# A change to a kernel

A Trainium2 kernel in Tile for eight cores. Each change is traced through the code before it is run; then its result is given, and at the end why.

## The inputs

From the reference program:

~~~python
kernel_name = 'mk_adaln_d1_jaxref_r4_1d2b17'
~~~

The reference program's inputs, by name, type and shape, before any split over the cores:

~~~text
L0_attn_x: bfloat16 [4, 512, 1024]
L0_attn_wq: bfloat16 [1024, 4096]
L0_attn_wk: bfloat16 [1024, 1024]
L0_attn_wv: bfloat16 [1024, 1024]
L0_attn_wo: bfloat16 [4096, 1024]
L0_ffn_gate_w: bfloat16 [8, 1024]
L0_ffn_lora_A: bfloat16 [8, 64, 1024]
L0_ffn_lora_B: bfloat16 [8, 1024, 64]
L0_c: bfloat16 [4, 1024]
L0_wmod: bfloat16 [1024, 6144]
~~~

## The kernel

This version passes the check below.

~~~python
import math
import ml_dtypes
import numpy as np
from concourse import bass, mybir
from concourse.libnrt import PhysicalAddress, get_dma_mask_from_physical, logical_to_physical_core_id
BF = mybir.dt.bfloat16
F32 = mybir.dt.float32
ALU = mybir.AluOpType
AF = mybir.ActivationFunctionType
AX = mybir.AxisListType
P = 128
S = 512
D = 1024
NEG = -1.0e30
def input_shard_spec():
    ab = ("core_a", "core_b")
    allc = ("core_a", "core_b", "hbm")
    return {
        "L0_attn_x": (ab, None, None),
        "L0_attn_wq": (None, "hbm"),
        "L0_attn_wk": (None, "hbm"),
        "L0_attn_wv": (None, "hbm"),
        "L0_attn_wo": ("hbm", None),
        "L0_c": (None, allc),
        "L0_wmod": (allc, None),
    }
def _tables():
    d = np.arange(P)
    inv = 10000.0 ** (-(d % 64).astype(np.float64) / 64.0)
    ang = np.arange(S)[None, :].astype(np.float64) * inv[:, None]
    cos = np.cos(ang)
    sin = np.sin(ang) * np.where(d < 64, 1.0, -1.0)[:, None]
    cs = np.concatenate([cos, sin], axis=1).astype(ml_dtypes.bfloat16)
    q = np.arange(P)[:, None]
    k = np.arange(P)[None, :]
    tail = np.where(k > q, 0.0, NEG)
    diag = np.where(k <= q, 0.0, NEG)
    mask = np.concatenate([tail, np.zeros((P, P)), diag], axis=1).astype(np.float32)
    ident = np.eye(P).astype(ml_dtypes.bfloat16)
    return cs, mask, ident
def kernel(tc, ins, outs):
    nc = tc.nc
    x_d, wq_d, wk_d, wv_d, wo_d = (ins["L0_attn_" + k] for k in ("x", "wq", "wk", "wv", "wo"))
    gw_d, la_d, lb_d = ins["L0_ffn_gate_w"], ins["L0_ffn_lora_A"], ins["L0_ffn_lora_B"]
    c_d, wm_d = ins["L0_c"], ins["L0_wmod"]
    out_d = outs[0]
    cs_np, mask_np, id_np = _tables()
    cs_t = nc.inline_tensor(cs_np, name="tab_cs")
    mask_t = nc.inline_tensor(mask_np, name="tab_mask")
    id_t = nc.inline_tensor(id_np, name="tab_id")
    G = [nc.dram_tensor("gath%d" % i, [8 * P, n], BF, kind="Internal").ap() for i, n in enumerate((D, 512, 512))]
    pid = nc.partition_id()
    hv = pid % 2
    bv = pid // 2
    with (
        tc.sbuf_pool(name="const", bufs=1) as cp,
        tc.sbuf_pool(name="work", bufs=2) as wp,
        tc.psum_pool(name="ps", bufs=2) as pp,
        tc.manual_schedule(engines={mybir.EngineType.SP}),
    ):
        def ct(shape, dt, name, tag=None):
            return cp.tile(shape, dt, name=name, tag=tag or name)
        wm1 = ct([P, 2048], BF, "wm1", tag="gg")
        wm2 = ct([P, 4096], BF, "wm2", tag="lbt")
        xs = ct([P, 4, D], BF, "xs")
        wq = [ct([P, 8, 512], BF, "wq%d" % g) for g in range(4)]
        wkv = ct([P, 8, 1024], BF, "wkv")
        lat = ct([P, 8, 512], BF, "lat")
        gt = ct([P, 8, 8], BF, "gt")
        cT = ct([P, 4], BF, "cT")
        cs = ct([P, 2, S], BF, "cs")
        mask = ct([P, 384], F32, "mask")
        ident = ct([P, P], BF, "ident")
        hT = ct([P, 8, S], BF, "hT")
        QT = ct([P, 16, S], BF, "QT")
        KT = ct([P, 4, S], BF, "KT")
        V = ct([P, 4, 512], BF, "V")
        OT = [ct([P, 16, 2, P], BF, "OT0"), ct([P, 16, 2, P], BF, "OT1")]
        m1 = ct([P, 64], F32, "m1")
        mg1 = ct([P, 8, 64], F32, "mg1")
        m2 = ct([P, 128], F32, "m2")
        mg2 = ct([P, 8, 128], F32, "mg2")
        xn = ct([P, 4, D], BF, "xn")
        recv = [ct([P, D], BF, "recv0"), ct([P, D], BF, "recv1")]
        xo = ct([P, 2, D], BF, "xo")
        gwr = ct([8, D], BF, "gwr")
        groups = [list(range(8))]
        sync_dep = mybir.DependencyInfo(mybir.DependencyClass.Sync, mybir.DependencyReason.DATA)
        nc.sync.dma_start(out=cT[:], in_=c_d[:, :].rearrange("b k -> k b"))
        nc.sync.dma_start(out=wm1[:], in_=wm_d[:, 0:2048])
        for t in range(4):
            nc.sync.dma_start(out=xs[:, t, :], in_=x_d[0, t * P:(t + 1) * P, :])
        nc.scalar.dma_start(out=ident[:], in_=id_t[:])
        ones = ct([P, P], BF, "ones")
        nc.vector.memset(ones[:], 1.0)
        mhalf = ct([P, 1], F32, "mhalf")
        nc.vector.memset(mhalf[:], -0.5)
        with tc.collective(replica_groups=groups, shared_outs=[mg1[:], mg2[:], recv[0][:], recv[1][:], G[0], G[1], G[2]], sems=7) as cc:
            s_m1, s_m2, s_r0, s_r1, s_g0, s_g1, s_g2 = cc.sems
            e1 = wp.tile([P, 4], F32, name="e1")
            nc.scalar.activation(out=e1[:], in_=cT[:], func=AF.Exp, scale=-1.0)
            nc.vector.tensor_scalar(out=e1[:], in0=e1[:], scalar1=1.0, scalar2=None, op0=ALU.add)
            nc.vector.reciprocal(out=e1[:], in_=e1[:])
            sl = ct([P, 4], BF, "sl")
            nc.vector.tensor_tensor(out=sl[:], in0=e1[:], in1=cT[:], op=ALU.mult)
            def mod_part(w, nb, dst):
                ps = pp.tile([P, 512], F32, name="pm", tag="pt", bufs=2)
                for i in range(nb):
                    nc.tensor.matmul(ps[:, i * 4:i * 4 + 4], w[:, i * P:(i + 1) * P], sl[:], start=True, stop=True)
                nc.scalar.copy(out=dst[:], in_=ps[:, 0:4 * nb])
            def mod_sum(mg, nb, name):
                dst = ct([P, nb], F32, name)
                nc.vector.tensor_reduce(out=dst[:], in_=mg[:].rearrange("p r (c b) -> p c b r", b=4)[:, :, bass.ds(bv, 1), :],
                                        axis=AX.X, op=ALU.add)
                return dst
            mod_part(wm1, 16, m1)
            inc = cc.remote_dma_broadcast_einops(mg1[:], m1[:], remote_sem=s_m1, repeat="R p f -> S p R f")
            cc.wait_inc(s_m1, inc, acquire=[mg1[:]])
            trig = cc.last_trigger.ins.name
            def held(out, in_):
                d = nc.sync.dma_start(out=out, in_=in_)
                tc.add_manual_dep(d.ins, trig, sync_dep, reason="behind the broadcast")
            wq_v = wq_d[:, :].rearrange("(c p) n -> p c n", p=P)
            wk_v = wk_d[:, :].rearrange("(c p) n -> p c n", p=P)
            wv_v = wv_d[:, :].rearrange("(c p) n -> p c n", p=P)
            for hf in range(2):
                held(wq[0][:, 4 * hf:4 * hf + 4, :], wq_v[:, 4 * hf:4 * hf + 4, 0:512])
            held(cs[:], cs_t[:].rearrange("p (a s) -> p a s", a=2))
            held(wkv[:, :, 0:512], wk_v)
            held(mask[:], mask_t[:])
            held(wkv[:, :, 512:1024], wv_v)
            held(wq[1][:], wq_v[:, :, 512:1024])
            held(wm2[:], wm_d[:, 2048:6144])
            held(wq[2][:], wq_v[:, :, 1024:1536])
            lar = ct([P, 4, D], BF, "lar", tag="xs")
            lbr = ct([P, 8, 8, 64], BF, "lbr", tag="xn")
            def warm(n, w):
                ps = pp.tile([P, 512], F32, name="wps", tag="mm", bufs=2)
                for _ in range(n):
                    nc.tensor.matmul(ps[:], ones[:], w, start=True, stop=True)
            warm(9, wm1[:, 0:512])
            mv = ct([P, 4, 2], F32, "mv")
            rst = ct([P, 4], F32, "rst")
            nmr = ct([P, 4], F32, "nmr")
            tps = []
            for cc2 in range(4):
                ps = pp.tile([P, 1024], BF, name="tp", tag=("s", "s", "s", "o")[cc2], bufs=(3, 3, 3, 1)[cc2])
                tps.append(ps)
            for t in range(4):
                st = wp.tile([P, 2, 6], F32, name="bst", bufs=4)
                for hf in range(2):
                    nc.vector.bn_stats(out=st[:, hf, :], in_=xs[:, t, hf * 512:(hf + 1) * 512])
                nc.vector.bn_aggr(out=mv[:, t, :], in_=st[:])
                nc.vector.tensor_scalar(out=rst[:, t:t + 1], in0=mv[:, t, 1:2], scalar1=1e-5, scalar2=None, op0=ALU.add)
                nc.gpsimd.tensor_tensor(out=rst[:, t:t + 1], in0=rst[:, t:t + 1], in1=mhalf[:], op=ALU.pow)
                cut = 512 if t == 3 else 0
                if cut:
                    nc.vector.tensor_scalar(out=xn[:, t, 0:cut], in0=xs[:, t, 0:cut], scalar1=mv[:, t, 0:1], scalar2=rst[:, t:t + 1],
                                            op0=ALU.subtract, op1=ALU.mult)
                nc.vector.tensor_scalar(out=nmr[:, t:t + 1], in0=mv[:, t, 0:1], scalar1=rst[:, t:t + 1], scalar2=-1.0, op0=ALU.mult, op1=ALU.mult)
                nc.scalar.activation(out=xn[:, t, cut:D], in_=xs[:, t, cut:D], func=AF.Identity, bias=nmr[:, t:t + 1], scale=rst[:, t:t + 1])
                for c in range(8):
                    nc.tensor.transpose(tps[c // 2][:, (c % 2) * 512 + t * P:(c % 2) * 512 + (t + 1) * P], xn[:, t, c * P:(c + 1) * P], ident[:])
            msc = mod_sum(mg1, 16, "msc")
            nc.vector.tensor_scalar(out=msc[:, 8:16], in0=msc[:, 8:16], scalar1=1.0, scalar2=None, op0=ALU.add)
            for c in range(8):
                src = tps[c // 2][:, (c % 2) * 512:(c % 2 + 1) * 512]
                if c in (1, 4, 7):
                    nc.scalar.activation(out=hT[:, c, :], in_=src, func=AF.Identity, bias=msc[:, c:c + 1], scale=msc[:, 8 + c:9 + c])
                else:
                    nc.vector.tensor_scalar(out=hT[:, c, :], in0=src, scalar1=msc[:, 8 + c:9 + c], scalar2=msc[:, c:c + 1],
                                            op0=ALU.mult, op1=ALU.add)
            nc.sync.dma_start(out=lar[:], in_=la_d.rearrange("e r d -> (e r) d").rearrange("(t p) d -> p t d", p=P))
            for e in range(8):
                nc.sync.dma_start(out=lbr[:, :, e, :], in_=lb_d[e].rearrange("(p t) r -> p t r", p=P))
            held(wq[3][:], wq_v[:, :, 1536:2048])
            held(gwr[:], gw_d[:, :])
            for p in range(2):
                nc.sync.dma_start(out=xo[:, p, :], in_=x_d[0, bass.ds((hv + 2 * p) * P, P), :])
            def proj_head(w, col, dst):
                q1 = wp.tile([P, S], BF, name="q1", bufs=4)
                ps = pp.tile([P, 512], F32, name="mmp", tag="mm", bufs=2)
                for c in range(8):
                    nc.tensor.matmul(ps[:], w[:, c, col:col + P], hT[:, c, :], start=(c == 0), stop=(c == 7))
                    if c == 3:
                        yield 1.05
                nc.scalar.copy(out=q1[:], in_=ps[:])
                qa = wp.tile([P, S], BF, name="qa", bufs=3)
                qb = wp.tile([P, S], BF, name="qb", bufs=3)
                nc.vector.tensor_tensor(out=qa[:], in0=q1[:], in1=cs[:, 0, :], op=ALU.mult)
                nc.vector.tensor_tensor(out=qb[0:64, :], in0=q1[64:128, :], in1=cs[64:128, 1, :], op=ALU.mult)
                nc.vector.tensor_tensor(out=qb[64:128, :], in0=q1[0:64, :], in1=cs[0:64, 1, :], op=ALU.mult)
                nc.vector.tensor_tensor(out=dst, in0=qa[:], in1=qb[:], op=ALU.add)
                yield 1.05
            def proj_q(i):
                yield from proj_head(wq[i // 4], (i % 4) * P, QT[:, i, :])
            def proj_k(g):
                yield from proj_head(wkv, g * P, KT[:, g, :])
            def proj_v(t):
                ps = pp.tile([P, 512], F32, name="mmp", tag="mm", bufs=2)
                for c in range(8):
                    nc.tensor.matmul(ps[:], hT[:, c, t * P:(t + 1) * P], wkv[:, c, 512:1024], start=(c == 0), stop=(c == 7))
                    if c == 3:
                        yield 1.05
                nc.scalar.copy(out=V[:, t, :], in_=ps[:])
                yield 1.05
            scale = 1.0 / math.sqrt(128.0)
            def attn_a(g, t):
                nk = min(t + 1, 3)
                w = nk * P
                k0 = t + 1 - nk
                nm = wp.tile([P, 4], F32, name="nm", bufs=3)
                rs = wp.tile([P, 4], F32, name="rs", bufs=3)
                ex = wp.tile([P, 4, 384], BF, name="ex", bufs=3)
                dg = wp.tile([P, 4, P], BF, name="dg", bufs=3)
                for j in range(4):
                    ps = pp.tile([P, 512], F32, name="sp", tag="s", bufs=3)
                    nc.tensor.matmul(ps[:, 0:w], QT[:, 4 * g + j, t * P:(t + 1) * P], KT[:, g, k0 * P:(t + 1) * P], start=True, stop=True)
                    nc.vector.tensor_tensor_reduce(out=ps[:, 0:w], in0=ps[:, 0:w], in1=mask[:, 384 - w:384], scale=-scale, scalar=3.0e38,
                                                   op0=ALU.add, op1=ALU.min, accum_out=nm[:, j:j + 1])
                    nc.scalar.activation(out=ex[:, j, 0:w], in_=ps[:, 0:w], func=AF.Exp, bias=nm[:, j:j + 1], scale=-1.0,
                                         accum_out=rs[:, j:j + 1])
                nc.vector.reciprocal(out=rs[:], in_=rs[:])
                for j in range(4):
                    nc.vector.tensor_scalar(out=dg[:, j, :], in0=ident[:], scalar1=rs[:, j:j + 1], scalar2=None, op0=ALU.mult)
                return ex, dg
            def attn_b(g, t, ex, dg):
                nk = min(t + 1, 3)
                pts = []
                for b in range(nk):
                    pt = pp.tile([P, 512], F32, name="ptp", tag="pt", bufs=2)
                    for j in range(4):
                        nc.tensor.matmul(pt[:, j * P:(j + 1) * P], ex[:, j, b * P:(b + 1) * P], dg[:, j, :], start=True, stop=True)
                    ptb = wp.tile([P, 512], BF, name="ptb", bufs=6)
                    if b == 1 and t != 1:
                        nc.vector.tensor_copy(out=ptb[:], in_=pt[:])
                    else:
                        nc.scalar.copy(out=ptb[:], in_=pt[:])
                    pts.append(ptb)
                return pts
            def attn_c(g, t, pts):
                nk = min(t + 1, 3)
                k0 = t + 1 - nk
                po = pp.tile([P, 512], F32, name="pop", tag="o", bufs=1)
                for b in range(nk):
                    nc.tensor.matmul(po[:], V[:, k0 + b, g * P:(g + 1) * P], pts[b][:], start=(b == 0), stop=(b == nk - 1))
                slot = hv if t % 2 else 1 - hv
                nc.scalar.copy(out=OT[t // 2][:, 4 * g:4 * g + 4, bass.ds(slot, 1), :].rearrange("p h o q -> p (h o) q"),
                               in_=po[:].rearrange("p (h q) -> p h q", h=4))
            late = {}
            def mod2_send():
                mod_part(wm2, 32, m2)
                yield 1.0
                inc = cc.remote_dma_broadcast_einops(mg2[:], m2[:], remote_sem=s_m2, repeat="R p f -> S p R f")
                cc.wait_inc(s_m2, inc, acquire=[mg2[:]])
            def mod2_use():
                ms2 = mod_sum(mg2, 32, "ms2")
                late["ms2"] = ms2
                nc.vector.tensor_scalar(out=ms2[:, 16:24], in0=ms2[:, 16:24], scalar1=1.0, scalar2=None, op0=ALU.add)
                gg = ct([P, 2, D], BF, "gg")
                late["gg"] = gg
                for i, c0 in enumerate((0, 24)):
                    v = ms2[:, c0:c0 + 8]
                    sg = ct([P, 8], F32, "sg%d" % i)
                    nc.vector.tensor_scalar(out=sg[:], in0=v, scalar1=0.0, scalar2=0.5, op0=ALU.is_ge, op1=ALU.subtract)
                    nc.vector.tensor_tensor(out=v, in0=v, in1=sg[:], op=ALU.mult)
                    nc.vector.tensor_scalar(out=v, in0=v, scalar1=0.125, scalar2=4.0, op0=ALU.max, op1=ALU.mult)
                    nc.vector.tensor_tensor(out=v, in0=v, in1=sg[:], op=ALU.mult)
                    for hf in range(2):
                        ps = pp.tile([P, 512], F32, name="mmp", tag="mm", bufs=2)
                        for c in range(4):
                            dgm = wp.tile([P, P], BF, name="dgm", bufs=2)
                            nc.vector.tensor_scalar(out=dgm[:], in0=ident[:], scalar1=v[:, hf * 4 + c:hf * 4 + c + 1], scalar2=None, op0=ALU.mult)
                            nc.tensor.matmul(ps[:, c * P:(c + 1) * P], ones[:], dgm[:], start=True, stop=True)
                        nc.scalar.copy(out=gg[:, i, hf * 512:(hf + 1) * 512], in_=ps[:])
                        yield 0.5
            gtr = {}
            def lora_a(c):
                ps = pp.tile([P, 1024], BF, name="tpa", tag="mm", bufs=2)
                for t in range(4):
                    nc.tensor.transpose(ps[:, t * P:(t + 1) * P], lar[:, t, c * P:(c + 1) * P], ident[:])
                nc.tensor.transpose(ps[:, 512:520], gwr[:, c * P:(c + 1) * P], ident[0:8, 0:8])
                nc.scalar.copy(out=lat[:, c, :], in_=ps[:, 0:512])
                nc.vector.tensor_copy(out=gt[:, c, :], in_=ps[:, 512:520])
                yield 0.5
            def lora_b(ep):
                if ep == 0:
                    late["lbt"] = ct([P, 4, D], BF, "lbt")
                ps = pp.tile([P, 1024], BF, name="tpa", tag="mm", bufs=2)
                for c in range(8):
                    nc.tensor.transpose(ps[:, c * P:(c + 1) * P],
                                        lbr[:, c, 2 * ep:2 * ep + 2, :].rearrange("p e r -> p (e r)"), ident[:])
                nc.vector.tensor_tensor(out=late["lbt"][:, ep, :].rearrange("x (q t) -> x t q", t=8),
                                        in0=ps[:].rearrange("x (t q) -> x t q", t=8),
                                        in1=late["gg"][:, 1, :].rearrange("x (q t) -> x t q", t=8), op=ALU.mult)
                yield 1.0
            wo = {}
            def load_wo(q):
                w = ct([P, 4, D], BF, "wo%d" % q, tag="wq%d" % q)
                nc.sync.dma_start(out=w[:], in_=wo_d[q * 512:(q + 1) * 512, :].rearrange("(h p) n -> p h n", p=P))
                for h in range(4):
                    wo[4 * q + h] = w[:, h, :]
            x2s = [ct([P, D], F32, "x2a"), ct([P, D], F32, "x2b")]
            sr = ct([P, 4, D], BF, "sr")
            def oproj_mm(p, slot, c0, n, ps):
                for h in range(16):
                    nc.tensor.matmul(ps[:, 0:n], OT[p][:, h, slot, :], wo[h][:, c0:c0 + n], start=(h == 0), stop=(h == 15))
                    if h in (3, 7, 11):
                        yield 1.05 * n / 512
            def oproj_send(p, hf, sem):
                cols = slice(hf * 512, hf * 512 + 512)
                ps = pp.tile([P, 512], F32, name="mmp", tag="mm", bufs=2)
                yield from oproj_mm(p, 0, hf * 512, 512, ps)
                nc.vector.tensor_tensor(out=sr[:, p, cols], in0=ps[:], in1=late["gg"][:, 0, cols], op=ALU.mult)
                if hf:
                    for arm in tc.SwitchCoreId([mybir.EngineType.Pool], n=128):
                        me = arm.pa.phys
                        pa = PhysicalAddress.from_phys(me ^ 1)
                        cc.remote_dma(recv[p][:], sr[:, p, :], remote_sem=sem, pid=pa.pnc, routing_id=pa.rid, dma_engine_mask=0xFFFF)
                    cc.wait_inc(sem, 16, acquire=[recv[p][:]], expected_ns=4000)
                    nc.vector.tensor_tensor(out=xo[:, p, :], in0=xo[:, p, :], in1=recv[p][:], op=ALU.add)
                yield 1.05
            def oproj_own(p, c0, n):
                x2 = x2s[p]
                cols = slice(c0, c0 + n)
                ps = pp.tile([P, 512], F32, name="mmp", tag="mm", bufs=2)
                yield from oproj_mm(p, 1, c0, n, ps)
                nc.vector.tensor_tensor(out=x2[:, cols], in0=ps[:, 0:n], in1=late["gg"][:, 0, cols], op=ALU.mult)
                nc.vector.tensor_tensor(out=x2[:, cols], in0=x2[:, cols], in1=xo[:, p, cols], op=ALU.add)
                yield 1.05 * n / 512
            def ffn(p, sems):
                x2 = x2s[p]
                ms2 = late["ms2"]
                cuts = [(0, 512), (512, 256), (768, 256)] if p else [(0, 512), (512, 512)]
                st = wp.tile([P, len(cuts), 6], F32, name="bst%d" % p, bufs=1)
                for i, (c0, n) in enumerate(cuts):
                    nc.vector.bn_stats(out=st[:, i, :], in_=x2[:, c0:c0 + n])
                mv2 = wp.tile([P, 2], F32, name="mv2")
                nc.vector.bn_aggr(out=mv2[:], in_=st[:])
                r2 = wp.tile([P, 1], F32, name="r2")
                nc.vector.tensor_scalar(out=r2[:], in0=mv2[:, 1:2], scalar1=1e-5, scalar2=None, op0=ALU.add)
                nc.gpsimd.tensor_tensor(out=r2[:], in0=r2[:], in1=mhalf[:], op=ALU.pow)
                xn2 = wp.tile([P, D], BF, name="xn2", bufs=1)
                for hf in range(2):
                    cols = slice(hf * 512, hf * 512 + 512)
                    nc.vector.tensor_scalar(out=xn2[:, cols], in0=x2[:, cols], scalar1=mv2[:, 0:1], scalar2=r2[:], op0=ALU.subtract, op1=ALU.mult)
                if p:
                    warm(16, late["lbt"][:, 0, 0:512])
                h2 = wp.tile([P, 1024], BF, name="h2", bufs=1)
                for q in range(2):
                    ps = pp.tile([P, 1024], BF, name="tpf", tag="s", bufs=3)
                    for c in range(4 * q, 4 * q + 4):
                        nc.tensor.transpose(ps[:, (c % 4) * P:(c % 4 + 1) * P], xn2[:, c * P:(c + 1) * P], ident[:])
                    for c in range(4 * q, 4 * q + 4):
                        pc = ps[:, (c % 4) * P:(c % 4 + 1) * P]
                        if c % 2:
                            nc.scalar.activation(out=h2[:, c * P:(c + 1) * P], in_=pc, func=AF.Identity, bias=ms2[:, 8 + c:9 + c], scale=ms2[:, 16 + c:17 + c])
                        else:
                            nc.vector.tensor_scalar(out=h2[:, c * P:(c + 1) * P], in0=pc, scalar1=ms2[:, 16 + c:17 + c], scalar2=ms2[:, 8 + c:9 + c],
                                                    op0=ALU.mult, op1=ALU.add)
                pg = pp.tile([P, 512], F32, name="pgp", tag="pt", bufs=2)
                for c in range(8):
                    nc.tensor.matmul(pg[:, 0:8], h2[:, c * P:(c + 1) * P], gt[:, c, :], start=(c == 0), stop=(c == 7))
                lg = wp.tile([P, 8], F32, name="lg")
                nc.vector.tensor_copy(out=lg[:], in_=pg[:, 0:8])
                m8 = wp.tile([P, 8], F32, name="m8")
                nc.vector.max(out=m8[:], in_=lg[:])
                nm8 = wp.tile([P, 1], F32, name="nm8")
                nc.vector.tensor_scalar(out=nm8[:], in0=m8[:, 0:1], scalar1=-1.0, scalar2=None, op0=ALU.mult)
                el = wp.tile([P, 8], F32, name="el")
                nc.scalar.activation(out=el[:], in_=lg[:], func=AF.Exp, bias=nm8[:], scale=1.0)
                nc.vector.tensor_copy(out=m8[:, 2:8], in_=m8[:, 0:1].to_broadcast([P, 6]))
                lr = wp.tile([P, 8], F32, name="lr")
                nc.vector.match_replace(out=lr[:], in_to_replace=m8[:], in_values=lg[:], imm_value=-3.0e38)
                nc.vector.tensor_tensor(out=lr[:], in0=lr[:], in1=lg[:], op=ALU.not_equal)
                sm = wp.tile([P, 1], F32, name="sm")
                nc.vector.tensor_tensor_reduce(out=el[:], in0=el[:], in1=lr[:], scale=1.0, scalar=0.0, op0=ALU.mult, op1=ALU.add,
                                               accum_out=sm[:])
                nc.vector.reciprocal(out=sm[:], in_=sm[:])
                pz = pp.tile([P, 512], F32, name="pzp", tag="pt", bufs=2)
                for c in range(8):
                    nc.tensor.matmul(pz[:], h2[:, c * P:(c + 1) * P], lat[:, c, :], start=(c == 0), stop=(c == 7))
                z = wp.tile([P, 8, 64], BF, name="z")
                nc.vector.tensor_tensor(out=z[:], in0=pz[:].rearrange("p (e r) -> p e r", e=8),
                                        in1=el[:].unsqueeze(2).to_broadcast([P, 8, 64]), op=ALU.mult)
                zf = z[:].rearrange("p e r -> p (e r)")
                ps2 = pp.tile([P, 1024], BF, name="tpf", tag="s", bufs=3)
                for k in range(4):
                    nc.tensor.transpose(ps2[:, k * P:(k + 1) * P], zf[:, k * P:(k + 1) * P], ident[:])
                zT = wp.tile([P, 512], BF, name="zT")
                nc.vector.tensor_copy(out=zT[:], in_=ps2[:, 0:512])
                for hf in range(2):
                    cols = slice(hf * 512, hf * 512 + 512)
                    pb = pp.tile([P, 512], F32, name="pbp", tag="pt", bufs=2)
                    for k in range(4):
                        nc.tensor.matmul(pb[:], zT[:, k * P:(k + 1) * P], late["lbt"][:, k, cols], start=(k == 0), stop=(k == 3))
                    nc.vector.scalar_tensor_tensor(out=sr[:, 2 + p, cols], in0=pb[:], scalar=sm[:], in1=x2[:, cols], op0=ALU.mult, op1=ALU.add)
                    if len(sems) == 2:
                        gather(p, G[1 + hf], cols, sems[hf])
                if len(sems) == 1:
                    gather(p, G[0], slice(0, D), sems[0])
            def gather(p, g, cols, sem):
                rs = sr[:, 2 + p, cols]
                for arm in tc.SwitchCoreId([mybir.EngineType.Pool, mybir.EngineType.SP], n=512):
                    r = arm.logical % 8
                    root = logical_to_physical_core_id((arm.logical - r) % 128, arm.node_id_4 & 1, trn_type="TRN2")
                    pa = PhysicalAddress.from_phys(root)
                    if r:
                        mk = get_dma_mask_from_physical(arm.pa.phys % 128, root)
                        cc.remote_dma(g[r * P:(r + 1) * P, :], rs, remote_sem=sem, pid=pa.pnc, routing_id=arm.pa.rid, dma_engine_mask=mk)
                    else:
                        n = 0
                        for r2 in range(1, 8):
                            ph = logical_to_physical_core_id(arm.logical % 128 + r2, arm.node_id_4 & 1, trn_type="TRN2")
                            n += bin(get_dma_mask_from_physical(ph, root)).count("1")
                        cc.wait_inc(sem, n, acquire=[g], expected_ns=6000)
                        r0 = 2 * p * P
                        nc.sync.dma_start(out=out_d[0, r0:r0 + P, cols], in_=rs)
                        nc.sync.dma_start(out=out_d[0, r0 + P:r0 + 2 * P, cols], in_=g[P:2 * P, :])
                        nc.sync.dma_start(out=out_d[1:4, r0:r0 + 2 * P, cols], in_=g[2 * P:, :].rearrange("(b q) d -> b q d", b=3))
            fill = []
            def run(gens):
                for g in gens:
                    for _ in g:
                        pass
            def feed(us):
                while us > 0 and fill:
                    try:
                        us -= next(fill[0][1])
                    except StopIteration:
                        fill.pop(0)
            def feed_to(key):
                while any(k == key for k, _ in fill):
                    feed(0.01)
            run([proj_k(0)] + [proj_q(j) for j in range(4)] + [proj_v(0)])
            for t in range(1, 4):
                fill.append(("v%d" % t, proj_v(t)))
            fill.append(("k1", proj_k(1)))
            fill += [("q%d" % i, proj_q(i)) for i in range(4, 8)]
            fill.append(("m", mod2_send()))
            fill.append(("k2", proj_k(2)))
            la = [("la", lora_a(c)) for c in range(8)]
            for i in range(8, 12):
                fill.append(("q%d" % i, proj_q(i)))
                if i == 9:
                    fill.append(("m", mod2_use()))
                if i >= 10:
                    fill.append(la.pop(0))
            fill.append(("k3", proj_k(3)))
            for i in range(12, 16):
                fill.append(("q%d" % i, proj_q(i)))
                fill.append(la.pop(0))
            fill += la
            fill += [("lb", lora_b(c)) for c in range(4)]
            units = [(g, t) for g in range(4) for t in range(2)] + [(g, t) for g in range(4) for t in (2, 3)]
            st = attn_a(*units[0])
            for i, u in enumerate(units):
                if i + 1 < len(units):
                    g, t = units[i + 1]
                    if i < 8:
                        feed_to("q%d" % (4 * g + 3))
                        feed_to("v%d" % t)
                    nxt = attn_a(g, t)
                if i == 8:
                    for q in range(4):
                        load_wo(q)
                    for hf in range(2):
                        fill.append(("o", oproj_send(0, hf, s_r0)))
                    for hf in range(2):
                        fill.append(("o", oproj_own(0, hf * 512, 512)))
                rate = 5.5 if i < 8 else 2.2
                feed(rate * 0.5)
                pts = attn_b(*u, *st)
                feed(rate * 0.3)
                attn_c(*u, pts)
                feed(rate * 0.2)
                st = nxt
            feed(1000.0)
            run([oproj_send(1, 0, s_r1), oproj_send(1, 1, s_r1)])
            ffn(0, [s_g0])
            run([oproj_own(1, 0, 512), oproj_own(1, 512, 256), oproj_own(1, 768, 256)])
            ffn(1, [s_g1, s_g2])
~~~

## The check

Each version is built for the chip and then run in the instruction-level simulator with its race detector on. The run must end, and the outputs must be finite and agree with the reference within bounds. A version can fail by a data race, a semaphore race, a deadlock, NaN or inf, wrong values, a read of memory that it has not written, or a refusal by the build. The simulator fills memory that was never written with NaN and refuses most reads of bytes that still belong to an earlier tile. Tile gives a tile its slot at its first write; tiles of one tag take their slots in the order in which the code first writes them, while other ready work may be reordered; a deadlock over slots is found when the kernel is built.

## Change 1, to the kernel above

~~~diff
--- before.py
+++ after.py
@@ -268,10 +268,10 @@
                     nc.vector.tensor_tensor(out=v, in0=v, in1=sg[:], op=ALU.mult)
                     for hf in range(2):
                         ps = pp.tile([P, 512], F32, name="mmp", tag="mm", bufs=2)
+                        dgm = wp.tile([P, 4, P], BF, name="dgm", bufs=2)
                         for c in range(4):
-                            dgm = wp.tile([P, P], BF, name="dgm", bufs=2)
-                            nc.vector.tensor_scalar(out=dgm[:], in0=ident[:], scalar1=v[:, hf * 4 + c:hf * 4 + c + 1], scalar2=None, op0=ALU.mult)
-                            nc.tensor.matmul(ps[:, c * P:(c + 1) * P], ones[:], dgm[:], start=True, stop=True)
+                            nc.vector.tensor_scalar(out=dgm[:, c, :], in0=ident[:], scalar1=v[:, hf * 4 + c:hf * 4 + c + 1], scalar2=None, op0=ALU.mult)
+                        nc.tensor.matmul(ps[:], ones[:], dgm[:].rearrange("p c q -> p (c q)"), start=True, stop=True)
                         nc.scalar.copy(out=gg[:, i, hf * 512:(hf + 1) * 512], in_=ps[:])
                         yield 0.5
             gtr = {}
@@ -433,25 +433,17 @@
                 while any(k == key for k, _ in fill):
                     feed(0.01)
             run([proj_k(0)] + [proj_q(j) for j in range(4)] + [proj_v(0)])
+            run([mod2_send()])
             for t in range(1, 4):
                 fill.append(("v%d" % t, proj_v(t)))
             fill.append(("k1", proj_k(1)))
             fill += [("q%d" % i, proj_q(i)) for i in range(4, 8)]
-            fill.append(("m", mod2_send()))
             fill.append(("k2", proj_k(2)))
             la = [("la", lora_a(c)) for c in range(8)]
-            for i in range(8, 12):
-                fill.append(("q%d" % i, proj_q(i)))
-                if i == 9:
-                    fill.append(("m", mod2_use()))
-                if i >= 10:
-                    fill.append(la.pop(0))
-            fill.append(("k3", proj_k(3)))
-            for i in range(12, 16):
-                fill.append(("q%d" % i, proj_q(i)))
-                fill.append(la.pop(0))
-            fill += la
-            fill += [("lb", lora_b(c)) for c in range(4)]
+            lb = [("lb", lora_b(c)) for c in range(4)]
+            fill += [("q8", proj_q(8)), la.pop(0), ("q9", proj_q(9)), ("m", mod2_use()), ("q10", proj_q(10)), la.pop(0), ("q11", proj_q(11)), lb.pop(0)]
+            fill += [("k3", proj_k(3)), la.pop(0), ("q12", proj_q(12)), lb.pop(0), ("q13", proj_q(13)), la.pop(0), la.pop(0)]
+            fill += [("q14", proj_q(14)), lb.pop(0), ("q15", proj_q(15)), lb.pop(0)] + la
             units = [(g, t) for g in range(4) for t in range(2)] + [(g, t) for g in range(4) for t in (2, 3)]
             st = attn_a(*units[0])
             for i, u in enumerate(units):
~~~

### Trace

1. The diff, hunk by hunk.
 - Hunk 1 (`mod2_use`): `dgm` in pool `wp` grows from `[P, P]` to `[P, 4, P]` BF with `bufs=2`. The four 128-column matmuls into `ps` (PSUM tag "mm") become one of 512 columns.
 - Hunk 2a: `mod2_send()` is run directly after `proj_v(0)`. It touches `wm2`, `m2`, `mg2`, PSUM tag "pt" and semaphore `s_m2`.
 - Hunk 2b: the fill list is rebuilt. `lora_a` and `lora_b` are interleaved with the q projections, touching tags "lbt", "gg" and "mm".

2. Is the wide matmul legal and equal? For hf=0 the writes `dgm[:, c, :]` cover columns 0:128, 128:256, 256:384 and 384:512. The view "p c q -> p (c q)" is contiguous with 512 columns. The output is 512 fp32 = 2048 bytes, exactly one bank, and the Trainium skill's TensorE page puts the moving operand limit at 128×512. Column c*128+q sums `dgm` over partitions, giving v[q, hf*4+c] as before. `start=True` clears the bank, and all 512 columns are then written. Reads of `dgm` follow all four writes through tile dependencies. The values are right.

3. Does early `mod2_send` read unwritten data or stall for ever? `held(wm2[:], wm_d[:, 2048:6144])` precedes it in the code and on the manually ordered SP queue. In front of it there stand only loads into fresh slots, gated by `trig`, the first broadcast's trigger. That trigger needs `m1`, which needs `wm1` and `sl`, and neither depends on `wm2`. `lar` and `lbr`, which wait for `xs` and `xn`, come after `wm2` on SP. The matmuls therefore stall for a finite time and no cycle forms.

4. Is `s_m2` ambiguous, or `mg2` overwritten? Only this broadcast increments `s_m2`, and `wait_inc(s_m2, inc, acquire=[mg2[:]])` travels with the function. `mg2` has one reader, `mod_sum(mg2, 32, "ms2")`, written later. No second broadcast reuses it. On Pool the earlier `pow` instructions do not depend on it, and the next Pool compute is in `ffn`. This closes.

5. Shared tags. "gg": the readers of `wm1` are `mod_part(wm1, 16, m1)` and `warm(9, wm1[:, 0:512])`, both before `mod2_use` writes `gg`. "lbt": the last reader of `wm2` is `mod_part(wm2, 32, m2)`, now earlier still, and `lora_b(0)` first writes `lbt` after q11. PSUM "pt": the second `pm` takes the second of two slots, and its reader `nc.scalar.copy(out=dst[:]...)` follows at once.

6. Fill list. `lb` pops: after q11, q12, q14 and q15, so ep = 0, 1, 2, 3. The ep==0 entry sets `late["lbt"]` first, and "m" (`mod2_use`) stands before it and sets `late["gg"]`. `la` pops: after q8, q10 and k3, then two after q13, making five; `+ la` appends the remaining three, eight in all. k2 precedes q8 and k3 precedes q12. `feed_to("q15")` runs at i=5, before `load_wo` at i=8, so the `wq` readers are already emitted. `feed(1000.0)` drains the rest before `ffn`. The order holds.

7. Does the bigger `dgm` still fit? Its growth is 2×(1024−256) = 1536 bytes per partition, so the total is formed.
 Pool `cp`, large entries:
 - gg 4096, lbt 8192, xs 8192, wq0-3 32768, wkv 16384, lat 8192: 77824.
 - cs 2048, mask 1536, ident 256, hT 8192, QT 16384, KT 4096, V 4096, OT 16384: 52992, running 130816.
 - m1 256, mg1 2048, m2 512, mg2 4096, xn 8192, recv 4096, xo 4096, gwr 2048: 25344, running 156160. `gwr` has 8 partitions but reserves on all 128.
 - ones 256, x2a/x2b 8192, sr 8192, gt 128: 16768, running 172928.
 Small entries: cT 8, mhalf 4, sl 8, mv 32, rst 16, nmr 16, msc 64, ms2 128, sg0/sg1 64: 340. `cp` is 173268.

8. Pool `wp`, open at the same time.
 - q1 4096, qa 3072, qb 3072, ex 9216, dg 3072, ptb 6144, dgm 2048, xn2 2048, h2 2048, z 2048, zT 2048: 38912.
 - Small: e1 32, bst 192, nm 48, rs 48, bst0 48, bst1 72, mv2 16, r2 8, lg 64, m8 64, nm8 8, el 64, lr 64, sm 8: 736.
 `wp` is 39648. Together the pools take 212916 bytes before padding.

9. The limit. The Trainium skill's SBUF page gives 224 KiB active less 16 KiB of descriptor scratch, about 208 KiB = 212992 bytes. Unpadded, 76 bytes remain. SBUF tiles are padded to 32 bytes per partition, which adds:
 - in `cp`: cT 24, mhalf 28, sl 24, rst 16, nmr 16 = 108;
 - in `wp`: e1 32, bst 64, nm 48, rs 48, bst0 16, bst1 24, mv2 48, r2 56, nm8 56, sm 56 = 448.
 The padded total is 213472, which is 480 bytes over. With the old `dgm` it is 211936, which leaves 1056 bytes, so the count agrees with the earlier version building. A growth of 1536 exceeds that remainder.

10. Does any release make room? The added bytes belong to the tag's own `bufs=2` slots, and both pools stay open in one `with` to the end. Tag sharing is already counted ("gg", "lbt", "xs", "xn", "wq0" to "wq3"). PSUM stays at s 3 + o 1 + pt 2 + mm 2 = 8 banks. Nothing printed returns the bytes.

11. Weighing. The reordering, the semaphores and the wide matmul all close. The one fault is the SBUF total, met at build time on every schedule, ahead of any run. The uncertainty is the exact usable limit, which the skill gives as approximate. The forecast is that the build refuses the kernel for lack of SBUF space.

Verdict before the run: the build refuses it (chance of passing: 21 in 100).

### Result

The version was refused by the build.

~~~text
ValueError: Not enough space for pool "work" with 39.15625 kb per partition, max_allocated=0 in MemoryType.SB. There was 38.53125 kb per partition left
Pool allocated at kernel.py:68
~~~

## Trying a fix

Steps 7 to 9 found this fault. "work" needs 39.15625 kb, their 40096 padded bytes; 38.53125 kb, 39456 bytes, is left, so 640 are missing. The wide `dgm` set it off. `zT` has its size and is written only in `ffn`, so one tag can serve both.

~~~diff
--- before.py
+++ after.py
@@ -269,5 +269,5 @@
                     for hf in range(2):
                         ps = pp.tile([P, 512], F32, name="mmp", tag="mm", bufs=2)
-                        dgm = wp.tile([P, 4, P], BF, name="dgm", bufs=2)
+                        dgm = wp.tile([P, 4, P], BF, name="dgm", tag="dgm", bufs=2)
                         for c in range(4):
                             nc.vector.tensor_scalar(out=dgm[:, c, :], in0=ident[:], scalar1=v[:, hf * 4 + c:hf * 4 + c + 1], scalar2=None, op0=ALU.mult)
@@ -388,5 +388,5 @@
                 for k in range(4):
                     nc.tensor.transpose(ps2[:, k * P:(k + 1) * P], zf[:, k * P:(k + 1) * P], ident[:])
-                zT = wp.tile([P, 512], BF, name="zT")
+                zT = wp.tile([P, 512], BF, name="zT", tag="dgm", bufs=2)
                 nc.vector.tensor_copy(out=zT[:], in_=ps2[:, 0:512])
                 for hf in range(2):
~~~

Sharing the tag removes two slots of 1024 bytes: "work" falls from 40096 to 38048 bytes, which leaves 1408 of the 39456. All four `dgm` tiles are written and read before `feed(1000.0)` ends, and both `zT` tiles come later in `ffn`, so no slot cycle forms. The wide matmul and the early `mod2_send` stay. The remaining risk is a fault in the reordering that the refusal hid, which looks small. Chance of passing: 88 in 100.

The patched version passed the check.

The run confirms that the space the shared tag frees is enough, with both `dgm` slots kept, and that no slot deadlock, race or wrong value arises from it or from the reordering; it was not run on a chip. The patch cures the fault for the check. It gives up separate storage: the `zT` writes in `ffn` now wait for the last uses of `dgm`. Neither hunk was tested alone.

## Why change 1 failed

The pools `const` and `work` are open together, so the slots of both must fit in one partition budget, each slot rounded up to 32 bytes. A tag takes its largest tile times its `bufs`. Before the change only the smaller tile protected these lines: with the old `dgm` the pool took 38560 bytes and fitted with 896 to spare.

On a chip. The build refuses this version, so no program exists and nothing reaches a chip.

The trace in hindsight. The forecast was right. Steps 7 to 9 decided it: the growth of 1536 bytes exceeds the room that was left. Three figures in step 9 are false. "480 bytes over" should be 640, "leaves 1056 bytes" should be 896, and "76 bytes remain" should be 84 bytes short. All three come from taking 212992 bytes as the room for the printed tiles. The space left for `work` and the padded 173376 bytes that the trace counts for `const` make 212832, so 160 bytes are not accounted for by the trace's count. The result settles the doubt of step 11 for this kernel. The patched version keeps the reordering and the wide matmul, so its pass supports the closures in steps 2 to 6 under the check. Two details in them are wrong without changing a conclusion. In step 2, `start=True` clears the written-bits of the bank, not its data. In step 3, the loads of `cT`, `wm1` and `xs` also stand in front of `wm2` on SP and are not gated by `trig`.

To carry over. When a change widens a rotating SBUF tile in a nearly full kernel, multiply the growth of its tag's largest tile by `bufs` and add up every open pool with the 32-byte padding. Treat a margin of a few hundred bytes as uncertain, since some bytes may be taken outside the printed tiles.
